# A change to a kernel

A Trainium2 kernel in Tile. Each change is traced through the code before it is run; then its result is given, and at the end why.

## The inputs

From the reference program:

~~~python
kernel_name = 'mk_perceiver_d1_seqx_r4_3a2d67'
~~~

The reference program's inputs, by name, type and shape:

~~~text
x: float32 [64, 64, 256]
ctx_1024: float32 [64, 256, 256]
L0_xattn_Wq: float32 [256, 256]
L0_xattn_bq: float32 [256]
L0_xattn_Wk: float32 [256, 256]
L0_xattn_bk: float32 [256]
L0_xattn_Wv: float32 [256, 256]
L0_xattn_bv: float32 [256]
L0_xattn_Wo: float32 [256, 256]
L0_xattn_bo: float32 [256]
L0_attn_w_qkv: float32 [256, 768]
L0_attn_b_qkv: float32 [768]
L0_attn_w_out: float32 [256, 256]
L0_attn_b_out: float32 [256]
L0_ffn_w_gate: float32 [1024, 256]
L0_ffn_w_up: float32 [1024, 256]
L0_ffn_w_down: float32 [256, 1024]
~~~

## The kernel

This version passes the check below.

~~~python
from contextlib import ExitStack
import concourse.bass as bass
import concourse.tile as tile
from concourse import mybir
from concourse._compat import with_exitstack
F32 = mybir.dt.float32
BF16 = mybir.dt.bfloat16
AF = mybir.ActivationFunctionType
ALU = mybir.AluOpType
AX = mybir.AxisListType
PSUM = bass.MemoryType.PSUM
P = 128
D = 256
H = 16
E = D // H
KC = D // P
NJ = P // (2 * E)
B = 64
T = 64
S = 256
SC = S // P
G = 8
NG = B // G
NT = G * T
NI = NT // P
FF = 1024
FC = FF // P
MAGIC = 12582912.0
NEG = -3.0e38
EPS = 1e-5
@with_exitstack
def tile_perceiver(ctx: ExitStack, tc: tile.TileContext, a: dict, out: bass.AP):
    nc = tc.nc
    order = ctx.enter_context(ExitStack())
    const = ctx.enter_context(tc.tile_pool(name="const", bufs=1))
    io = ctx.enter_context(tc.tile_pool(name="io", bufs=3))
    act = ctx.enter_context(tc.tile_pool(name="act", bufs=2))
    att = ctx.enter_context(tc.tile_pool(name="att", bufs=2))
    small = ctx.enter_context(tc.tile_pool(name="small", bufs=4))
    ps_sc = ctx.enter_context(tc.tile_pool(name="ps_sc", bufs=1, space=PSUM))
    ps_mm = ctx.enter_context(tc.tile_pool(name="ps_mm", bufs=4, space=PSUM))
    def mm_tile(name, dtype=F32):
        return ps_mm.tile([P, 512 if dtype == F32 else 1024], dtype, tag="mm", name=name)
    def constant(name, dtype=F32, eng=None):
        src = a[name]
        t = const.tile(list(src.shape), dtype, name=name)
        (eng or nc.scalar).dma_start(t, src)
        return t
    def load_x(g):
        t = io.tile([P, NI, D], F32, tag="x", name=f"x_{g}", bufs=4)
        nc.sync.dma_start(t, a["x"][g])
        return t
    def load_ctx(bp):
        t = io.tile([P, KC, 2 * S], F32, tag="cT", name=f"cT_{bp}", bufs=2)
        nc.sync.dma_start(t, a["ctx"][bp])
        return t
    cTs = {0: load_ctx(0)}
    wT = {n: constant("w" + n, eng=nc.sync) for n in "kv"}
    bkc = constant("bk_c")
    xs = {0: load_x(0)}
    ident = constant("ident")
    wT["q"] = constant("wq", eng=nc.sync)
    par = constant("par")
    qpar = constant("qpar")
    bqc, bqkc = constant("bq_c"), constant("bqk_c")
    bqc, bqkc = constant("bq_c"), constant("bqk_c")
    sel = constant("sel", BF16)
    cTs[1] = load_ctx(1)
    wT["o"] = constant("wo", eng=nc.sync)
    causal = constant("causal")
    bvc, bv2c = constant("bv_c"), constant("bv2_c")
    brow = att.tile([P, 2, D], F32, tag="PT", name="brow")
    for i, name in enumerate(("bo_r", "bo2_r")):
        nc.scalar.dma_start(brow[:, i, :], a[name])
    xs[1] = load_x(1)
    wqkv = constant("wqkv", eng=nc.sync)
    wout = constant("wout", eng=nc.sync)
    ident16 = const.tile([P, P], BF16, name="ident16")
    nc.vector.tensor_copy(ident16, ident)
    magic = const.tile([P, 1], F32, name="magic")
    nc.gpsimd.memset(magic, MAGIC)
    mhalf = const.tile([P, NI], F32, name="mhalf")
    nc.gpsimd.memset(mhalf, -0.5)
    ones = const.tile([P, P], F32, name="ones")
    nc.gpsimd.memset(ones, 1.0)
    def query_bias(col, name):
        t = const.tile([P, KC, 2], F32, name=name)
        for hg in range(KC):
            nc.vector.tensor_scalar(t[:, hg, :], qpar, col[:, hg:hg + 1], None, ALU.mult)
        return t
    bqm, bqm2 = query_bias(bqc, "bqm"), query_bias(bqkc, "bqm2")
    def out_bias(w, vcol, brow, name):
        rep = att.tile([P, KC, P], F32, tag="PS", name=f"rep_{name}")
        nc.vector.tensor_copy(rep, vcol.unsqueeze(2).to_broadcast([P, KC, P]))
        pm = mm_tile(f"ob_{name}")
        for kc in range(KC):
            nc.tensor.matmul(pm[:, 0:D], rep[:, kc, :], w[:, kc, :], start=(kc == 0),
                             stop=(kc == KC - 1))
        t = const.tile([P, D], F32, name=name)
        nc.vector.tensor_tensor(t, pm[:, 0:D], brow, ALU.add)
        return t
    msl = []
    for i in range(2):
        t = const.tile([P, NJ, 32], BF16, name=f"msl_{i}")
        nc.gpsimd.memset(t, 0.0)
        msl.append(t)
    def load_quantised(name, ni, no, eng):
        raw = att.tile([P, ni, no], F32, tag="PT", name=f"wffn_{name}")
        eng.dma_start(raw, a["w" + name])
        flat = raw.rearrange("p c d -> p (c d)")
        part = small.tile([P, 1], F32, tag="wpart", name=f"wpart_{name}")
        nc.vector.tensor_reduce(part, flat, AX.X, ALU.add, apply_absolute_value=True)
        total = mm_tile(f"wtotal_{name}")
        nc.tensor.matmul(total[:, 0:1], ones, part, start=True, stop=True)
        unit = const.tile([P, 1], F32, name=f"unit_{name}")
        nc.vector.tensor_scalar(unit, total[:, 0:1], 1.0 / (P * ni * no), EPS, ALU.mult, ALU.max)
        scale = small.tile([P, 1], F32, tag="wscale", name=f"wscale_{name}")
        nc.vector.reciprocal(scale, unit)
        nc.vector.tensor_scalar(flat, flat, scale, MAGIC, ALU.mult, ALU.add)
        nc.vector.tensor_scalar(flat, flat, MAGIC + 1.0, MAGIC - 1.0, ALU.min, ALU.max)
        t = const.tile([P, ni, no], BF16, name=f"wq_{name}")
        nc.gpsimd.tensor_scalar(t.rearrange("p c d -> p (c d)"), flat, MAGIC, None, ALU.subtract)
        return t, unit
    def ln_stats(src, name, mv, tiles):
        for i in tiles:
            st = small.tile([P, 6], F32, tag="st", name=f"st_{name}_{i}")
            nc.vector.bn_stats(st, src[:, i, :])
            nc.vector.bn_aggr(mv[:, i, :], st)
    def ln_rstd(mv, name):
        var = small.tile([P, NI], F32, tag="var", name=f"var_{name}")
        nc.gpsimd.tensor_scalar(var, mv[:, :, 1], EPS, None, ALU.add)
        y = small.tile([P, NI], F32, tag="rstd", name=f"rstd_{name}")
        nc.gpsimd.tensor_tensor(y, var, mhalf, ALU.pow)
        t = small.tile([P, NI], F32, tag="newton", name=f"newton_{name}")
        nc.gpsimd.tensor_tensor(t, y, y, ALU.mult)
        nc.gpsimd.tensor_tensor(t, t, var, ALU.mult)
        nc.gpsimd.tensor_scalar(t, t, -0.5, 1.5, ALU.mult, ALU.add)
        nc.gpsimd.tensor_tensor(y, y, t, ALU.mult)
        return y
    def ln_apply(src, mv, y, name):
        xn = act.tile([P, NI, D], F32, tag="xn", name=f"xn_{name}", bufs=2)
        for i in range(NI):
            nc.vector.tensor_scalar(xn[:, i, :], src[:, i, :], mv[:, i, 0:1], y[:, i:i + 1],
                                    ALU.subtract, ALU.mult)
        return xn
    def moments(name):
        return small.tile([P, NI, 2], F32, tag="mv", name=f"mv_{name}")
    def transposed(src, name, t, kc):
        pt = mm_tile(f"tp_{name}_{kc}")
        for i in range(NI):
            nc.tensor.transpose(pt[:, i * P:(i + 1) * P], src[:, i, kc * P:(kc + 1) * P], ident)
        nc.scalar.copy(t[:, kc, :], pt)
    def features(w, c0, src, name):
        pm = mm_tile(name)
        for kc in range(KC):
            nc.tensor.matmul(pm, w[:, kc, c0:c0 + P], src[:, kc, :], start=(kc == 0),
                             stop=(kc == KC - 1))
        return pm
    def queries(w, bias, xnT, name, qm, hg):
        pm = features(w, hg * P, xnT, f"q_{name}_{hg}")
        for h in range(2):
            nc.scalar.activation(qm[:, hg, :, h, :], pm.rearrange("p (b q) -> p b q", q=T),
                                 AF.Identity, bias=bias[:, hg, h:h + 1], scale=qpar[:, h:h + 1])
    def keys(w, c0, bias, src, name, kT, hg):
        pm = features(w, c0 + hg * P, src, f"k_{name}_{hg}")
        nc.scalar.activation(kT[:, hg, :], pm, AF.Identity, bias=bias)
    def values(w, c0, src, name, v, i0):
        pm = mm_tile(f"v_{name}_{i0}")
        for i in range(2):
            for kc in range(KC):
                nc.tensor.matmul(pm[:, i * D:(i + 1) * D],
                                 src[:, kc, (i0 + i) * P:(i0 + i + 1) * P],
                                 w[:, kc, c0:c0 + D], start=(kc == 0), stop=(kc == KC - 1))
        nc.scalar.copy(v[:, i0:i0 + 2, :], pm.rearrange("p (i d) -> p i d", d=D))
    def add_projected(w, yT, xg, name, i):
        pm = mm_tile(f"o_{name}_{i}")
        for kc in range(KC):
            nc.tensor.matmul(pm[:, 0:D], yT[:, kc, i * P:(i + 1) * P], w[:, kc, :], start=(kc == 0),
                             stop=(kc == KC - 1))
        later.append((0.5, lambda: nc.vector.tensor_tensor(xg[:, i, :], pm[:, 0:D], xg[:, i, :],
                                                           ALU.add)))
    def add_bias(xg, bias, i0):
        nc.gpsimd.tensor_tensor(xg[:, i0:i0 + 2, :], xg[:, i0:i0 + 2, :],
                                bias.unsqueeze(1).to_broadcast([P, 2, D]), ALU.add)
    def scores_max(n, qm, kT):
        sc = ps_sc.tile([P, NJ, 512], F32, tag="sc", name=f"sc_{n}")
        b, k0 = n % G, (n % 2) * S
        for hg in range(KC):
            for j in range(NJ):
                r = slice(2 * E * j, 2 * E * (j + 1))
                nc.tensor.matmul(sc[:, j, hg * S:(hg + 1) * S],
                                 qm[r, hg, b, :, :].rearrange("p h q -> p (h q)"),
                                 kT[r, hg, k0:k0 + S], start=True, stop=True)
        nm = small.tile([P, NJ, KC], F32, tag="nm", name=f"nm_{n}")
        nc.vector.tensor_reduce(nm, sc.rearrange("p j (c s) -> p j c s", s=S), AX.X, ALU.max,
                                negate=True)
        ms = msl[n % 2]
        nc.vector.tensor_copy(ms[:, :, 0:KC], nm)
        nc.vector.tensor_tensor(nm, nm, ms[:, :, 0:KC], ALU.subtract)
        nc.vector.tensor_copy(ms[:, :, KC:2 * KC], nm)
        nc.vector.tensor_tensor(ms[:, :, 2 * KC:3 * KC], nm, ms[:, :, KC:2 * KC], ALU.subtract)
        return ms
    def max_rows(n, ms):
        pt = mm_tile(f"mtp_{n}", BF16)
        nc.tensor.transpose(pt[:, 0:P], ms.rearrange("p j s -> p (j s)"), ident16)
        mT = small.tile([P, P], BF16, tag="mT", name=f"mT_{n}", bufs=2)
        nc.scalar.copy(mT, pt[:, 0:P])
        return mT
    def probabilities(n, qm, kT, mT):
        b, k0 = n % G, (n % 2) * S
        sc = ps_sc.tile([P, NJ, 512], F32, tag="sc", name=f"scT_{n}")
        for hg in range(KC):
            for j in range(NJ):
                r = slice(2 * E * j, 2 * E * (j + 1))
                nc.tensor.matmul(sc[:, j, hg * S:(hg + 1) * S], sel[r, hg, :],
                                 mT[r, :].unsqueeze(1).to_broadcast([2 * E, SC, P]),
                                 start=True, stop=False, skip_group_check=True)
            for c in range(SC):
                for j in range(NJ):
                    r = slice(2 * E * j, 2 * E * (j + 1))
                    o = hg * S + c * P
                    nc.tensor.matmul(sc[:, j, o:o + P], kT[r, hg, k0 + c * P:k0 + (c + 1) * P],
                                     qm[r, hg, b, :, :].rearrange("p h q -> p (h q)"),
                                     start=False, stop=True, skip_group_check=True)
        pT = att.tile([P, NJ, KC, SC, P], F32, tag="PT", name=f"PT_{n}")
        pS = att.tile([P, NJ, KC, P], F32, tag="PS", name=f"PS_{n}")
        for j in range(0, NJ, 2):
            nc.scalar.activation(pT[:, j:j + 2].rearrange("p j c k n -> p j (c k n)"), sc[:, j:j + 2, :],
                                 AF.Exp)
            nc.gpsimd.tensor_tensor(pS[:, j:j + 2], pT[:, j:j + 2, :, 0, :], pT[:, j:j + 2, :, 1, :],
                                    ALU.add)
        return pT, pS
    def cross_av(n, pT, pS, v, yT):
        av = mm_tile(f"av_{n}")
        for hg in range(KC):
            for c in range(SC):
                for j in range(NJ):
                    d0 = hg * P + 2 * E * j
                    nc.tensor.matmul(av[2 * E * j:2 * E * (j + 1), hg * P:(hg + 1) * P],
                                     v[:, (n % 2) * SC + c, d0:d0 + 2 * E], pT[:, j, hg, c, :],
                                     start=(c == 0), stop=(c == SC - 1))
        for hg in range(KC):
            for j in range(NJ):
                nc.tensor.matmul(av[2 * E * j:2 * E * (j + 1), D + hg * P:D + (hg + 1) * P],
                                 ones[:, 0:2 * E], pS[:, j, hg, :], start=True, stop=True)
        a4 = av.rearrange("p (c h q) -> p c h q", h=2, q=T)
        t = small.tile([P, 2 * KC, T], F32, tag="keep", name=f"keep_{n}", bufs=2)
        nc.scalar.activation(t, a4[:, :, 0, :], AF.Copy, scale=par[:, 0:1])
        later.append((1.4, lambda: cross_out(n, a4, t, yT)))
    def cross_out(n, a4, t, yT):
        nc.vector.scalar_tensor_tensor(t, a4[:, :, 1, :], par[:, 1:2], t, ALU.mult, ALU.add)
        nc.vector.reciprocal(t[:, KC:, :], t[:, KC:, :])
        b = n % G
        nc.vector.tensor_tensor(yT[:, :, b * T:(b + 1) * T], t[:, 0:KC, :], t[:, KC:, :], ALU.mult)
    def later_stats(src, name, mv, tiles):
        later.append((0.6 * len(tiles), lambda: ln_stats(src, name, mv, tiles)))
    def self_attention(g, xg, yTa):
        nm = f"s{g}"
        d, s, pTs = {}, {}, {}
        def add_cross(i):
            if not i:
                d["mv"] = moments(nm)
            add_projected(wT["o"], yTa, xg, f"a{g}", i)
            later_stats(xg, nm, d["mv"], (i,))
        def root():
            d["y"] = ln_rstd(d["mv"], nm)
        def norm():
            d["xn"] = ln_apply(xg, d["mv"], d["y"], nm)
        def turn(kc):
            if not kc:
                d["xnT"] = act.tile([P, KC, NT], F32, tag="xnT", name=f"xnT_{nm}")
            transposed(d["xn"], nm, d["xnT"], kc)
        def query(hg):
            if not hg:
                d["qm"] = act.tile([P, KC, G, 2, T], F32, tag="sqm", name=f"sqm_{g}", bufs=1)
            queries(wqkv, bqm2, d["xnT"], nm, d["qm"], hg)
        def key(hg):
            if not hg:
                d["kT"] = act.tile([P, KC, NT], F32, tag="skT", name=f"skT_{g}", bufs=1)
            keys(wqkv, D, bqkc[:, KC + hg:KC + hg + 1], d["xnT"], nm, d["kT"], hg)
        def value(i0):
            if not i0:
                d["v"] = act.tile([P, NI, D], F32, tag="sv", name=f"sv_{g}", bufs=1)
            values(wqkv, 2 * D, d["xnT"], nm, d["v"], i0)
        def scores(hg, j0):
            scs = [mm_tile(f"ssc_{g}_{hg}_{j0 + i}") for i in range(2)]
            for b in range(G):
                for h in range(2):
                    for i in range(2):
                        r = slice(2 * E * (j0 + i), 2 * E * (j0 + i + 1))
                        nc.tensor.matmul(scs[i][h * T:(h + 1) * T, b * T:(b + 1) * T],
                                         d["qm"][r, hg, b, h, :], d["kT"][r, hg, b * T:(b + 1) * T],
                                         start=True, stop=True)
            for i in range(2):
                later.append((1.4, lambda i=i: masked(hg, j0 + i, scs[i])))
        def masked(hg, j, sc):
            k = f"{nm}_{hg}_{j}"
            t = s[hg, j] = att.tile([P, G, T], F32, tag="s", name=f"s_{k}", bufs=4)
            nc.vector.tensor_tensor(t, sc.rearrange("p (b k) -> p b k", k=T),
                                    causal.unsqueeze(1).to_broadcast([P, G, T]), ALU.add)
            mx = small.tile([P, G], F32, tag="smax", name=f"smax_{k}")
            nc.vector.tensor_reduce(mx, t, AX.X, ALU.max)
            nc.gpsimd.tensor_tensor(t, t, mx.unsqueeze(2).to_broadcast([P, G, T]), ALU.subtract)
        def exps(hg, j0):
            for j in (j0, j0 + 1):
                nc.scalar.activation(s[hg, j], s[hg, j], AF.Exp)
        def normalise(hg, j0):
            for j in (j0, j0 + 1):
                later.append((0.85, lambda j=j: divided(hg, j)))
        def divided(hg, j):
            t = s[hg, j]
            tot = small.tile([P, G], F32, tag="stot", name=f"stot_{nm}_{hg}_{j}")
            nc.vector.reduce_sum(tot, t, axis=AX.X)
            nc.vector.reciprocal(tot, tot)
            nc.gpsimd.tensor_tensor(t, t, tot.unsqueeze(2).to_broadcast([P, G, T]), ALU.mult)
        def transpose(hg, j0):
            for j in (j0, j0 + 1):
                t = s.pop((hg, j))
                pt = mm_tile(f"stp_{g}_{hg}_{j}")
                for bp in range(G // 2):
                    nc.tensor.transpose(pt[:, bp * P:(bp + 1) * P],
                                        t[:, 2 * bp:2 * bp + 2, :].rearrange("p b k -> p (b k)"),
                                        ident)
                pT = pTs[hg, j] = att.tile([P, G // 2, P], F32, tag="spT", name=f"spT_{g}_{hg}_{j}",
                                           bufs=4)
                nc.scalar.copy(pT.rearrange("p b n -> p (b n)"), pt)
        def product(hg):
            if not hg:
                d["yT"] = act.tile([P, KC, NT], F32, tag="yT", name=f"yT_{nm}", bufs=3)
            av = [mm_tile(f"sav_{g}_{hg}_{bl}") for bl in range(2)]
            for bp in range(G // 2):
                for bl in range(2):
                    r = slice(bl * T, (bl + 1) * T)
                    for j in range(NJ):
                        d0 = hg * P + 2 * E * j
                        nc.tensor.matmul(av[bl][2 * E * j:2 * E * (j + 1), bp * P:(bp + 1) * P],
                                         d["v"][r, bp, d0:d0 + 2 * E], pTs[hg, j][r, bp, :], start=True,
                                         stop=True)
            for bl in range(2):
                a4 = av[bl].rearrange("p (bp h q) -> p bp h q", h=2, q=T)
                t = small.tile([P, G // 2, T], F32, tag="skeep", name=f"skeep_{g}_{hg}_{bl}", bufs=2)
                nc.scalar.activation(t, a4[:, :, 0, :], AF.Copy, scale=par[:, 0:1])
                later.append((0.5, lambda bl=bl, a4=a4, t=t: keep(hg, bl, a4, t)))
        def keep(hg, bl, a4, t):
            y4 = d["yT"][:, hg, :].rearrange("p (bp bl q) -> p bp bl q", bl=2, q=T)
            nc.vector.scalar_tensor_tensor(y4[:, :, bl, :], a4[:, :, 1, :], par[:, 1:2], t, ALU.mult,
                                           ALU.add)
        def add_self(i):
            if not i:
                mvs[g] = moments(f"f{g}")
            add_projected(wout, d["yT"], xg, nm, i)
            later_stats(xg, f"f{g}", mvs[g], (i,))
        def step(pe, lag, *calls):
            return pe, lag, lambda: [f(*k) for f, *k in calls]
        return [
            *(step(True, 1, (add_cross, i)) for i in range(NI)), step(False, 1, (root,)),
            step(False, 2, (norm,)), step(True, 1, (turn, 0)), step(True, 1, (turn, 1)),
            step(True, 1, (query, 0)),
            step(True, 1, (key, 0)), step(True, 1, (query, 1)), step(True, 1, (key, 1)),
            step(True, 1, (scores, 0, 0)), step(True, 1, (value, 0)), step(True, 1, (scores, 0, 2)),
            step(True, 1, (value, 2), (exps, 0, 0)), step(False, 1, (normalise, 0, 0), (exps, 0, 2)),
            step(True, 2, (transpose, 0, 0), (normalise, 0, 2)), step(True, 1, (scores, 1, 0)),
            step(True, 1, (transpose, 0, 2)), step(True, 1, (scores, 1, 2)),
            step(True, 1, (product, 0), (exps, 1, 0)), step(False, 1, (normalise, 1, 0), (exps, 1, 2)),
            step(True, 2, (transpose, 1, 0), (normalise, 1, 2)), step(False, 1, (add_bias, xg, bo2_r, 0)),
            step(True, 1, (transpose, 1, 2)), step(True, 1, (product, 1), (add_bias, xg, bo2_r, 2)),
            *(step(True, 1, (add_self, i)) for i in range(NI))]
    def row_scale(src, name):
        k = src.shape[1]
        amax = small.tile([P, k], F32, tag=f"amax{k}", name=f"amax_{name}")
        nc.vector.tensor_reduce(amax, src, AX.X, ALU.max, apply_absolute_value=True)
        nc.vector.tensor_scalar(amax, amax, EPS, None, ALU.max)
        scale = small.tile([P, k], F32, tag=f"qscale{k}", name=f"qscale_{name}")
        nc.vector.reciprocal(scale, amax)
        nc.vector.tensor_scalar(scale, scale, 127.0, None, ALU.mult)
        unit = small.tile([P, k], F32, tag=f"qunit{k}", name=f"qunit_{name}")
        nc.vector.tensor_scalar(unit, amax, 1.0 / 127.0, None, ALU.mult)
        return scale, unit
    def ffn(g, xg):
        nm = f"f{g}"
        d, h, hqs, units, scs = {}, {}, {}, {}, {}
        def root():
            d["mv"] = mvs.pop(g)
            d["y"] = ln_rstd(d["mv"], nm)
        def norm():
            d["xn"] = ln_apply(xg, d["mv"], d["y"], nm)
        def row_scales():
            later.append((2.3, scale_rows))
        def scale_rows():
            scale, unit = row_scale(d["xn"], f"x{g}")
            u = d["u"] = small.tile([P, 2, NI], F32, tag="units", name=f"units_{g}", bufs=2)
            nc.vector.tensor_scalar(u[:, 0, :], unit, g_unit, None, ALU.mult)
            nc.vector.tensor_scalar(u[:, 1, :], unit, u_unit, None, ALU.mult)
            for i in range(NI):
                nc.vector.tensor_scalar(d["xn"][:, i, :], d["xn"][:, i, :], scale[:, i:i + 1], MAGIC,
                                        ALU.mult, ALU.add)
        def round_rows():
            d["q"] = act.tile([P, NI, D], BF16, tag="q", name=f"q_{nm}", bufs=1)
            nc.vector.tensor_scalar(d["q"], d["xn"], MAGIC, 127.0, ALU.subtract, ALU.min)
        def turn_rows():
            pt = mm_tile(f"qtp_{nm}", BF16)
            for i in range(NI):
                for kc in range(KC):
                    o = (i * KC + kc) * P
                    nc.tensor.transpose(pt[:, o:o + P], d["q"][:, i, kc * P:(kc + 1) * P], ident16)
            qT = d["qT"] = act.tile([P, NI, KC, P], BF16, tag="qT", name=f"qT_{nm}", bufs=1)
            nc.scalar.copy(qT.rearrange("p i k n -> p (i k n)"), pt)
        def gate_up(i, n0):
            gate, up = mm_tile(f"gate_{nm}_{i}_{n0}"), mm_tile(f"up_{nm}_{i}_{n0}")
            for w, pm in ((wg, gate), (wu, up)):
                for kc in range(KC):
                    nc.tensor.matmul(pm, d["qT"][:, i, kc, :], w[:, kc, n0:n0 + 512],
                                     start=(kc == 0), stop=(kc == KC - 1))
            if not n0:
                h[i] = act.tile([P, 1, FF], F32, tag="h", name=f"h_{nm}_{i}")
            sl = act.tile([P, 512], F32, tag="silu", name=f"silu_{nm}_{i}_{n0}")
            nc.scalar.activation(sl, gate, AF.Silu, scale=d["u"][:, 0, i:i + 1])
            later.append((0.75, lambda: nc.vector.scalar_tensor_tensor(
                h[i][:, 0, n0:n0 + 512], up, d["u"][:, 1, i:i + 1], sl, ALU.mult, ALU.mult)))
        def scale_hidden(i):
            scs[i], units[i] = row_scale(h[i], f"h{nm}_{i}")
            nc.vector.tensor_tensor(units[i], units[i], d_unit, ALU.mult)
        def round_hidden(i):
            nc.scalar.activation(h[i], h[i], AF.Identity, scale=scs[i], bias=magic)
            later.append((0.8, lambda: subtract(i)))
        def subtract(i):
            hq = hqs[i] = act.tile([P, FF], BF16, tag="hq", name=f"hq_{nm}_{i}", bufs=1)
            nc.vector.tensor_scalar(hq, h[i][:, 0, :], MAGIC, 127.0, ALU.subtract, ALU.min)
        def turn_hidden(i):
            pt = mm_tile(f"hqtp_{nm}_{i}", BF16)
            for k in range(FC):
                nc.tensor.transpose(pt[:, k * P:(k + 1) * P], hqs[i][:, k * P:(k + 1) * P], ident16)
            t = hqs[i] = act.tile([P, FC, P], BF16, tag="hqT", name=f"hqT_{nm}_{i}")
            nc.scalar.copy(t.rearrange("p k n -> p (k n)"), pt)
        def down(i):
            pm = mm_tile(f"down_{nm}_{i}")
            for k in range(FC):
                nc.tensor.matmul(pm[:, 0:D], hqs[i][:, k, :], wd[:, k, :], start=(k == 0),
                                 stop=(k == FC - 1))
            later.append((0.5, lambda: nc.vector.scalar_tensor_tensor(
                xg[:, i, :], pm[:, 0:D], units[i], xg[:, i, :], ALU.mult, ALU.add)))
        def first_half(i):
            if i >= 2 and i - 2 < NI:
                round_hidden(i - 2)
            if i < NI:
                gate_up(i, 0)
            if i >= 3:
                down(i - 3)
        def second_half(i):
            if i < NI:
                gate_up(i, 512)
            if 0 < i <= NI:
                later.append((2.1, lambda: scale_hidden(i - 1)))
            if i >= 2:
                turn_hidden(i - 2)
        def store():
            nc.gpsimd.dma_start(out[g], xg)
        steps = [(False, 1, root), (False, 2, norm), (False, 1, row_scales), (False, 2, round_rows),
                 (True, 1, turn_rows)]
        for i in range(NI + 3):
            steps.append((True, 1, lambda i=i: first_half(i)))
            if i < NI + 2:
                steps.append((True, 1, lambda i=i: second_half(i)))
        return steps + [(False, 1, store)]
    LEFT = 4
    streams = [[], []]
    count = [1, 1]
    ready = [0, 0]
    place = [0]
    later = []
    owner = [None]
    def flush(us=1e9):
        while later and us > 0:
            t, f = later.pop(0)
            us -= t
            f()
    def run(k):
        if any(o == k for o in owner[1:]):
            flush()
            del owner[1:]
        _, _, f = streams[k].pop(0)
        had = len(later)
        f()
        if len(later) > had:
            owner.append(k)
        if streams[k]:
            ready[k] = place[0] + streams[k][0][1]
    def fill():
        place[0] += 1
        able = [k for k in range(2) if len(streams[k]) > LEFT * k and ready[k] <= place[0]]
        for k in list(able):
            if not streams[k][0][0]:
                run(k)
                if not streams[k] or ready[k] > place[0] or not streams[k][0][0]:
                    able.remove(k)
        if able:
            run(max(able, key=lambda k: (not k and len(streams[0]) > count[0] - NI,
                                         len(streams[k]) / count[k] - 0.25 * k)))
    def finish(k):
        flush()
        while streams[k]:
            run(k)
            flush()
    def begin(k, steps):
        if not streams[k]:
            ready[k] = place[0]
        streams[k] += steps
        count[k] = len(steps)
    mvs = {}
    qms, kTs, vs, yTs = {}, {}, {}, {}
    def prepare(g):
        nm = f"a{g}"
        mv = moments(nm)
        for i0 in range(0, NI, 2):
            later_stats(xs[g], nm, mv, (i0, i0 + 1))
        yield
        y = ln_rstd(mv, nm)
        yield
        xn = ln_apply(xs[g], mv, y, nm)
        yield
        xnT = act.tile([P, KC, NT], F32, tag="xnT", name=f"xnT_{nm}")
        for kc in range(KC):
            transposed(xn, nm, xnT, kc)
        qms[g] = act.tile([P, KC, G, 2, T], F32, tag="qm", name=f"qm_{g}")
        yTs[g] = act.tile([P, KC, NT], F32, tag="yT", name=f"yT_a{g}", bufs=3)
        yield
        for hg in range(KC):
            queries(wT["q"], bqm, xnT, nm, qms[g], hg)
            if g:
                add_bias(xs[g], bo_r, 2 * hg)
            yield
    def project(bp, half):
        if half == 0:
            kTs[bp] = att.tile([P, KC, 2 * S], F32, tag="kT", name=f"kT_{bp}")
        if half < 2:
            keys(wT["k"], 0, bkc[:, half:half + 1], cTs[bp], f"a{bp}", kTs[bp], half)
        if half == 2:
            vs[bp] = att.tile([P, 2 * SC, D], F32, tag="v", name=f"v_{bp}")
        if half >= 2:
            values(wT["v"], 0, cTs[bp], f"a{bp}", vs[bp], 2 * (half - 2))
        if half == 3 and bp + 2 < B // 2:
            cTs[bp + 2] = load_ctx(bp + 2)
    order.enter_context(tc.manual_schedule(engines={
        mybir.EngineType.PE, mybir.EngineType.Activation, mybir.EngineType.DVE,
        mybir.EngineType.Pool}))
    first = prepare(0)
    for _ in range(3):
        next(first)
        flush()
    for half in range(4):
        project(0, half)
    for _ in first:
        pass
    ms = scores_max(0, qms[0], kTs[0])
    bo_r = out_bias(wT["o"], bvc, brow[:, 0, :], "bo_r1")
    ahead = iter(())
    for n in range(B):
        g, b, bp = n // G, n % G, n // 2
        mT = max_rows(n, ms)
        flush()
        if b == 0 and g:
            finish(0)
            begin(0, self_attention(g - 1, xs[g - 1], yTs[g - 1]))
            if g > 1:
                begin(1, ffn(g - 2, xs[g - 2]))
        fill()
        if b == 2:
            next(ahead, None)
        flush()
        pT, pS = probabilities(n, qms[g], kTs[bp], mT)
        fill()
        flush()
        if bp + 1 < B // 2:
            project(bp + 1, 2 * (n % 2))
        fill()
        flush()
        if n + 1 < B:
            ms = scores_max(n + 1, qms[(n + 1) // G], kTs[(n + 1) // 2])
        cross_av(n, pT, pS, vs[bp], yTs[g])
        next(ahead, None)
        fill()
        if bp + 1 < B // 2:
            project(bp + 1, 2 * (n % 2) + 1)
        fill()
        if b == 1 and g + 1 < NG:
            if g > 2:
                while len(streams[1]) > count[1]:
                    run(1)
            if g:
                xs[g + 1] = load_x(g + 1)
            ahead = prepare(g + 1)
        if n == 0:
            bo2_r = out_bias(wout, bv2c, brow[:, 1, :], "bo_r2")
        elif n == 1:
            for i0 in range(0, NI, 2):
                add_bias(xs[0], bo_r, i0)
        elif n == 2:
            wg, g_unit = load_quantised("gate", KC, FF, nc.sync)
        elif n == 4:
            wu, u_unit = load_quantised("up", KC, FF, nc.sync)
        elif n == 6:
            wd, d_unit = load_quantised("down", FC, D, nc.sync)
    finish(0)
    begin(0, self_attention(NG - 1, xs[NG - 1], yTs[NG - 1]))
    begin(1, ffn(NG - 2, xs[NG - 2]))
    while streams[0]:
        fill()
        flush()
    begin(1, ffn(NG - 1, xs[NG - 1]))
    finish(1)
    order.close()
def _layouts(inputs):
    import ml_dtypes
    import numpy as np
    def f(name):
        return np.asarray(inputs[name], dtype=np.float32)
    def tiles(w):
        return w.reshape(w.shape[0] // P, P, w.shape[1]).transpose(1, 0, 2)
    def column(v):
        return v.reshape(-1, P).T
    def row(v):
        return np.broadcast_to(v, (P, v.shape[0]))
    bqkv = f("L0_attn_b_qkv")
    first = (np.arange(P) // E) % 2 == 0
    par = np.stack([first, ~first], 1).astype(np.float32)
    slot = np.arange(P) % 32
    sel = np.stack([(slot < 3 * KC) & (slot % KC == hg) for hg in range(KC)], 1)
    q = np.arange(P) % T
    r = {
        "x": f("x").reshape(NG, NI, P, D).transpose(0, 2, 1, 3),
        "ctx": f("ctx_1024").reshape(B // 2, 2 * S, KC, P).transpose(0, 3, 2, 1),
        "ident": np.eye(P, dtype=np.float32),
        "par": par,
        "qpar": par * E ** -0.5,
        "sel": np.broadcast_to(sel[:, :, None], (P, KC, P)).astype(ml_dtypes.bfloat16),
        "causal": np.where(np.arange(T)[None, :] <= q[:, None], 0.0, NEG).astype(np.float32),
        "bq_c": column(f("L0_xattn_bq")), "bk_c": column(f("L0_xattn_bk")),
        "bv_c": column(f("L0_xattn_bv")), "bo_r": row(f("L0_xattn_bo")),
        "bqk_c": column(bqkv[:2 * D]), "bv2_c": column(bqkv[2 * D:]),
        "bo2_r": row(f("L0_attn_b_out")),
        "wqkv": tiles(f("L0_attn_w_qkv")), "wout": tiles(f("L0_attn_w_out")),
        "wgate": tiles(f("L0_ffn_w_gate").T), "wup": tiles(f("L0_ffn_w_up").T),
        "wdown": tiles(f("L0_ffn_w_down").T),
    }
    for n in "qkvo":
        r["w" + n] = tiles(f("L0_xattn_W" + n).T)
    return {k: np.ascontiguousarray(v) for k, v in r.items()}
def kernel(**inputs):
    import concourse.bacc as _bacc
    import concourse.tile as _tile
    from concourse import mybir as _mybir
    from concourse.bass_utils import run_bass_kernel_spmd as _run
    nc = _bacc.Bacc("TRN2", target_bir_lowering=False, num_devices=1)
    arrays, args = {}, {}
    for name, arr in _layouts(inputs).items():
        arrays[f"in_{name}_dram"] = arr
        args[name] = nc.dram_tensor(f"in_{name}_dram", arr.shape, _mybir.dt.from_np(arr.dtype),
                                    kind="ExternalInput").ap()
    out = nc.dram_tensor("out_0_dram", (NG, P, NI, D), F32, kind="ExternalOutput").ap()
    with _tile.TileContext(nc) as tc:
        tile_perceiver(tc, args, out)
    r = _run(nc, [arrays], core_ids=[0])
    got = r.results[0]["out_0_dram"].reshape(NG, P, NI, D)
    return got.transpose(0, 2, 1, 3).reshape(B, T, D)
~~~

## The check

Each version is built for the chip and then run in the instruction-level simulator with its race detector on. The run must end, and the outputs must be finite and agree with the reference within bounds. A version can fail by a data race, a semaphore race, a deadlock, NaN or inf, wrong values, a read of memory that it has not written, or a refusal by the build. The simulator fills memory that was never written with NaN and refuses most reads of bytes that still belong to an earlier tile. Tile gives a tile its slot at its first write; tiles of one tag take their slots in the order in which the code first writes them, while other ready work may be reordered; a deadlock over slots is found when the kernel is built.

## Change 1, to the kernel above

~~~diff
--- before.py
+++ after.py
@@ -177,8 +177,7 @@
         for kc in range(KC):
             nc.tensor.matmul(pm[:, 0:D], yT[:, kc, i * P:(i + 1) * P], w[:, kc, :], start=(kc == 0),
                              stop=(kc == KC - 1))
-        later.append((0.5, lambda: nc.vector.tensor_tensor(xg[:, i, :], pm[:, 0:D], xg[:, i, :],
-                                                           ALU.add)))
+        leave(0, lambda: nc.vector.tensor_tensor(xg[:, i, :], pm[:, 0:D], xg[:, i, :], ALU.add))
     def add_bias(xg, bias, i0):
         nc.gpsimd.tensor_tensor(xg[:, i0:i0 + 2, :], xg[:, i0:i0 + 2, :],
                                 bias.unsqueeze(1).to_broadcast([P, 2, D]), ALU.add)
@@ -246,14 +245,14 @@
         a4 = av.rearrange("p (c h q) -> p c h q", h=2, q=T)
         t = small.tile([P, 2 * KC, T], F32, tag="keep", name=f"keep_{n}", bufs=2)
         nc.scalar.activation(t, a4[:, :, 0, :], AF.Copy, scale=par[:, 0:1])
-        later.append((1.4, lambda: cross_out(n, a4, t, yT)))
+        leave(1, lambda: cross_out(n, a4, t, yT))
     def cross_out(n, a4, t, yT):
         nc.vector.scalar_tensor_tensor(t, a4[:, :, 1, :], par[:, 1:2], t, ALU.mult, ALU.add)
         nc.vector.reciprocal(t[:, KC:, :], t[:, KC:, :])
         b = n % G
         nc.vector.tensor_tensor(yT[:, :, b * T:(b + 1) * T], t[:, 0:KC, :], t[:, KC:, :], ALU.mult)
     def later_stats(src, name, mv, tiles):
-        later.append((0.6 * len(tiles), lambda: ln_stats(src, name, mv, tiles)))
+        leave(0, lambda: ln_stats(src, name, mv, tiles))
     def self_attention(g, xg, yTa):
         nm = f"s{g}"
         d, s, pTs = {}, {}, {}
@@ -292,7 +291,7 @@
                                          d["qm"][r, hg, b, h, :], d["kT"][r, hg, b * T:(b + 1) * T],
                                          start=True, stop=True)
             for i in range(2):
-                later.append((1.4, lambda i=i: masked(hg, j0 + i, scs[i])))
+                leave(0, lambda i=i: masked(hg, j0 + i, scs[i]))
         def masked(hg, j, sc):
             k = f"{nm}_{hg}_{j}"
             t = s[hg, j] = att.tile([P, G, T], F32, tag="s", name=f"s_{k}", bufs=4)
@@ -306,7 +305,7 @@
                 nc.scalar.activation(s[hg, j], s[hg, j], AF.Exp)
         def normalise(hg, j0):
             for j in (j0, j0 + 1):
-                later.append((0.85, lambda j=j: divided(hg, j)))
+                leave(1, lambda j=j: divided(hg, j))
         def divided(hg, j):
             t = s[hg, j]
             tot = small.tile([P, G], F32, tag="stot", name=f"stot_{nm}_{hg}_{j}")
@@ -340,7 +339,7 @@
                 a4 = av[bl].rearrange("p (bp h q) -> p bp h q", h=2, q=T)
                 t = small.tile([P, G // 2, T], F32, tag="skeep", name=f"skeep_{g}_{hg}_{bl}", bufs=2)
                 nc.scalar.activation(t, a4[:, :, 0, :], AF.Copy, scale=par[:, 0:1])
-                later.append((0.5, lambda bl=bl, a4=a4, t=t: keep(hg, bl, a4, t)))
+                leave(1, lambda bl=bl, a4=a4, t=t: keep(hg, bl, a4, t))
         def keep(hg, bl, a4, t):
             y4 = d["yT"][:, hg, :].rearrange("p (bp bl q) -> p bp bl q", bl=2, q=T)
             nc.vector.scalar_tensor_tensor(y4[:, :, bl, :], a4[:, :, 1, :], par[:, 1:2], t, ALU.mult,
@@ -359,11 +358,11 @@
             step(True, 1, (key, 0)), step(True, 1, (query, 1)), step(True, 1, (key, 1)),
             step(True, 1, (scores, 0, 0)), step(True, 1, (value, 0)), step(True, 1, (scores, 0, 2)),
             step(True, 1, (value, 2), (exps, 0, 0)), step(False, 1, (normalise, 0, 0), (exps, 0, 2)),
-            step(True, 2, (transpose, 0, 0), (normalise, 0, 2)), step(True, 1, (scores, 1, 0)),
-            step(True, 1, (transpose, 0, 2)), step(True, 1, (scores, 1, 2)),
+            step(True, 3, (transpose, 0, 0), (normalise, 0, 2)), step(True, 1, (scores, 1, 0)),
+            step(True, 2, (transpose, 0, 2)), step(True, 1, (scores, 1, 2)),
             step(True, 1, (product, 0), (exps, 1, 0)), step(False, 1, (normalise, 1, 0), (exps, 1, 2)),
-            step(True, 2, (transpose, 1, 0), (normalise, 1, 2)), step(False, 1, (add_bias, xg, bo2_r, 0)),
-            step(True, 1, (transpose, 1, 2)), step(True, 1, (product, 1), (add_bias, xg, bo2_r, 2)),
+            step(True, 3, (transpose, 1, 0), (normalise, 1, 2)), step(False, 1, (add_bias, xg, bo2_r, 0)),
+            step(True, 2, (transpose, 1, 2)), step(True, 1, (product, 1), (add_bias, xg, bo2_r, 2)),
             *(step(True, 1, (add_self, i)) for i in range(NI))]
     def row_scale(src, name):
         k = src.shape[1]
@@ -385,7 +384,7 @@
         def norm():
             d["xn"] = ln_apply(xg, d["mv"], d["y"], nm)
         def row_scales():
-            later.append((2.3, scale_rows))
+            leave(0, scale_rows)
         def scale_rows():
             scale, unit = row_scale(d["xn"], f"x{g}")
             u = d["u"] = small.tile([P, 2, NI], F32, tag="units", name=f"units_{g}", bufs=2)
@@ -415,14 +414,13 @@
                 h[i] = act.tile([P, 1, FF], F32, tag="h", name=f"h_{nm}_{i}")
             sl = act.tile([P, 512], F32, tag="silu", name=f"silu_{nm}_{i}_{n0}")
             nc.scalar.activation(sl, gate, AF.Silu, scale=d["u"][:, 0, i:i + 1])
-            later.append((0.75, lambda: nc.vector.scalar_tensor_tensor(
-                h[i][:, 0, n0:n0 + 512], up, d["u"][:, 1, i:i + 1], sl, ALU.mult, ALU.mult)))
+            leave(1, lambda: nc.vector.scalar_tensor_tensor(
+                h[i][:, 0, n0:n0 + 512], up, d["u"][:, 1, i:i + 1], sl, ALU.mult, ALU.mult))
         def scale_hidden(i):
             scs[i], units[i] = row_scale(h[i], f"h{nm}_{i}")
             nc.vector.tensor_tensor(units[i], units[i], d_unit, ALU.mult)
-        def round_hidden(i):
+        def scale_up(i):
             nc.scalar.activation(h[i], h[i], AF.Identity, scale=scs[i], bias=magic)
-            later.append((0.8, lambda: subtract(i)))
         def subtract(i):
             hq = hqs[i] = act.tile([P, FF], BF16, tag="hq", name=f"hq_{nm}_{i}", bufs=1)
             nc.vector.tensor_scalar(hq, h[i][:, 0, :], MAGIC, 127.0, ALU.subtract, ALU.min)
@@ -437,30 +435,30 @@
             for k in range(FC):
                 nc.tensor.matmul(pm[:, 0:D], hqs[i][:, k, :], wd[:, k, :], start=(k == 0),
                                  stop=(k == FC - 1))
-            later.append((0.5, lambda: nc.vector.scalar_tensor_tensor(
-                xg[:, i, :], pm[:, 0:D], units[i], xg[:, i, :], ALU.mult, ALU.add)))
+            leave(0, lambda: nc.vector.scalar_tensor_tensor(
+                xg[:, i, :], pm[:, 0:D], units[i], xg[:, i, :], ALU.mult, ALU.add))
         def first_half(i):
+            if i >= 3:
+                turn_hidden(i - 3)
             if i >= 2 and i - 2 < NI:
-                round_hidden(i - 2)
+                scale_up(i - 2)
             if i < NI:
                 gate_up(i, 0)
-            if i >= 3:
-                down(i - 3)
         def second_half(i):
             if i < NI:
                 gate_up(i, 512)
+            if i >= 3:
+                down(i - 3)
+            if i >= 2 and i - 2 < NI:
+                leave(0, lambda: subtract(i - 2))
             if 0 < i <= NI:
-                later.append((2.1, lambda: scale_hidden(i - 1)))
-            if i >= 2:
-                turn_hidden(i - 2)
+                leave(0, lambda: scale_hidden(i - 1))
         def store():
             nc.gpsimd.dma_start(out[g], xg)
         steps = [(False, 1, root), (False, 2, norm), (False, 1, row_scales), (False, 2, round_rows),
                  (True, 1, turn_rows)]
         for i in range(NI + 3):
-            steps.append((True, 1, lambda i=i: first_half(i)))
-            if i < NI + 2:
-                steps.append((True, 1, lambda i=i: second_half(i)))
+            steps += [(True, 1, lambda i=i: first_half(i)), (True, 1, lambda i=i: second_half(i))]
         return steps + [(False, 1, store)]
     LEFT = 4
     streams = [[], []]
@@ -469,24 +467,29 @@
     place = [0]
     later = []
     owner = [None]
-    def flush(us=1e9):
-        while later and us > 0:
-            t, f = later.pop(0)
-            us -= t
+    clock = [0]
+    def leave(delay, f):
+        later.append((clock[0] + delay, owner[0], f))
+    def tick():
+        clock[0] += 1
+        flush()
+    def flush(whose=None):
+        go = [e for e in later if whose == "all" or e[0] <= clock[0] or (whose is not None and
+                                                                        e[1] == whose)]
+        later[:] = [e for e in later if e not in go]
+        for _, _, f in go:
             f()
     def run(k):
-        if any(o == k for o in owner[1:]):
-            flush()
-            del owner[1:]
+        flush(k)
+        owner[0] = k
         _, _, f = streams[k].pop(0)
-        had = len(later)
         f()
-        if len(later) > had:
-            owner.append(k)
+        owner[0] = None
         if streams[k]:
             ready[k] = place[0] + streams[k][0][1]
     def fill():
         place[0] += 1
+        tick()
         able = [k for k in range(2) if len(streams[k]) > LEFT * k and ready[k] <= place[0]]
         for k in list(able):
             if not streams[k][0][0]:
@@ -497,10 +500,10 @@
             run(max(able, key=lambda k: (not k and len(streams[0]) > count[0] - NI,
                                          len(streams[k]) / count[k] - 0.25 * k)))
     def finish(k):
-        flush()
+        flush("all")
         while streams[k]:
             run(k)
-            flush()
+            flush("all")
     def begin(k, steps):
         if not streams[k]:
             ready[k] = place[0]
@@ -511,8 +514,7 @@
     def prepare(g):
         nm = f"a{g}"
         mv = moments(nm)
-        for i0 in range(0, NI, 2):
-            later_stats(xs[g], nm, mv, (i0, i0 + 1))
+        ln_stats(xs[g], nm, mv, range(NI))
         yield
         y = ln_rstd(mv, nm)
         yield
@@ -570,15 +572,19 @@
         pT, pS = probabilities(n, qms[g], kTs[bp], mT)
         fill()
         flush()
+        tick()
         if bp + 1 < B // 2:
             project(bp + 1, 2 * (n % 2))
         fill()
         flush()
         if n + 1 < B:
             ms = scores_max(n + 1, qms[(n + 1) // G], kTs[(n + 1) // 2])
+        tick()
         cross_av(n, pT, pS, vs[bp], yTs[g])
+        tick()
         next(ahead, None)
         fill()
+        tick()
         if bp + 1 < B // 2:
             project(bp + 1, 2 * (n % 2) + 1)
         fill()
~~~

### Trace

1. The hunks, in order.
- `add_projected`: the add into `xg` becomes `leave(0, ...)`; it reads an `mm` PSUM tile.
- `cross_av`: `cross_out` becomes `leave(1, ...)`; it touches `av`, `keep` and `yT`.
- `later_stats` and `masked` go to delay 0; `divided` and `keep` go to delay 1.
- Self-attention step lags change, 2 to 3 and 1 to 2, for the transposes.
- `scale_rows` goes to delay 0; the gate/up product, which writes `h` and reads `up` and `silu`, goes to delay 1.
- `round_hidden` is split: `scale_up` only does the activation, and `subtract` is left separately.
- `first_half` and `second_half` are rearranged: `turn_hidden(i - 3)` opens the first half, while `down(i - 3)` and `subtract(i - 2)` sit in the second half after `gate_up(i, 512)`. Tags touched: `h`, `hq`, `hqT`, `mm`.
- The step list always holds both halves, for i up to NI + 2.
- `leave`, `tick`, `flush(whose)` and `run` replace the FIFO and the owner list.
- `finish` uses `flush("all")`.
- `prepare` calls `ln_stats` at once.
- The main loop gains four `tick()` calls.

2. Queue mechanics. `leave` stores `(clock[0] + delay, owner[0], f)`. A plain `flush()` takes entries with `e[0] <= clock[0]`; `run(k)` first does `flush(k)`, which takes everything of stream k whatever its due time. Can a later step of a stream miss a result that an earlier step deferred? No: `e[1] == whose` covers it, and k = 0 is handled because the test is `whose is not None`. Main-loop entries carry owner None and go by clock alone. No deferred function calls `leave` itself, so none gets a wrong owner.

3. Main-loop entries. `cross_av` leaves `cross_out` at clock + 1, and the next line is `tick()`, which raises the clock and flushes. So `yT` is written in the same trip, before `add_cross` reads it after `finish(0)` at the next b = 0. The statistics in `prepare` read `xs[g]` before `ln_rstd`; `moments` is followed directly by `ln_stats`. Both close.

4. Self-attention. `masked(0, 0)` and `masked(0, 1)` are left by `scores(0, 0)` and emitted by the next `run(0)`; `exps(0, 0)` comes later. `divided(0, 0)` has delay 1, but `run(0)` emits it before `transpose(0, 0)`. Tag `s` has 4 slots: the fifth and sixth tiles are written by `masked(1, 0)` and `masked(1, 1)`, after `transpose(0, 0)` has popped and read tiles (0,0) and (0,1). In `add_cross`, the add and the statistics both have delay 0, so list order keeps the add first. The longer lags only space the steps.

5. The `mm` tag, 4 slots. Worst case is a second half run by the last `fill()` of a trip: `gate`, `up`, `down`, then `mtp` from `max_rows`, which makes four. The readers of `gate` and `mtp` are emitted at once on ScalarE. `flush()` emits the reader of `down`, and the tick of the next `fill()` emits the reader of `up` before another step allocates. In the other positions a `tick()` stands before `project` or `cross_av`. The count by itself fits.

6. The `hq` chain. `subtract(i - 2)` is left in `second_half(i)` and emitted no later than the start of the next stream 1 step, `first_half(i + 1)`, which calls `turn_hidden(i - 2)`. That reads `hqs[i - 2]` after its write and then replaces it with `hqT`; `down(i - 2)` in `second_half(i + 1)` reads `hqT`. With `bufs=1`, `hq` of i − 2 is first written after the transposes of i − 3 in `first_half(i)`. This closes.

7. Names and end of range. For i = 4, 5, 6, `scale_up(i - 2)` is guarded by `i - 2 < NI`, so it handles 2 and 3; `subtract` has the same guard; `turn_hidden(3)` and `down(3)` run at i = 6. `scs[i - 2]` comes from `scale_hidden(i - 2)`, left in `second_half(i - 1)`. All names exist in time.

8. The `h` tag. `h[i] = act.tile([P, 1, FF], F32, tag="h", ...)` has no own `bufs`, so the pool's `bufs=2` applies. The first write of `h[i]` is the deferred `scalar_tensor_tensor` of `gate_up(i, 0)`, on VectorE. The last read of `h[i - 2]` is `subtract(i - 2)`, `nc.vector.tensor_scalar(hq, h[i][:, 0, :], ...)`, also on VectorE. Which is emitted first?
- i = 0: `h[0]` is written and takes slot A.
- i = 1: `h[1]` is written and takes slot B. `scale_hidden(0)` is left in `second_half(1)`.
- `first_half(2)`: `scale_up(0)` rewrites `h[0]` on ScalarE. `gate_up(2, 0)` creates `h[2]` and leaves its product at delay 1.
- Between the steps, a tick or the `flush(1)` in `run(1)` emits that product, the first write of `h[2]`.
- `second_half(2)`: only now does `leave(0, lambda: subtract(i - 2))` register `subtract(0)`. It is emitted later still.

9. Does something release slot A earlier? The accesses of `h[0]` are its two products, `row_scale`, `scale_up(0)` and `subtract(0)`, and a tile is released only after all its accessors. So slot A waits for `subtract(0)`, and slot B waits for `subtract(1)`, left only in `second_half(3)`. The first write of `h[2]` therefore needs a slot that only a later VectorE instruction can free.

10. Could `subtract(0)` be moved ahead, being otherwise ready? The kernel body runs inside `tc.manual_schedule(engines={... DVE ...})`, entered as `order` and closed at the end, which names VectorE among the engines held in the written order. The Trainium skill (PSUM Partial Sum Buffer) also gives VectorE's queue as strict FIFO, so the chip would not pass the blocked product either. In the version before the change, `round_hidden(i - 2)` queued `subtract` before `gate_up(i, 0)` queued its product, and the FIFO `later` kept that order, so two slots sufficed. The new order needs three.

11. Is the path always reached? `begin(1, ffn(g - 2, ...))` first occurs at g = 2, n = 16, and NI = 4 makes i = 2 happen in every FFN. The result does not depend on which `fill()` runs the step, since `run(1)` flushes stream 1 before `second_half(2)` in all cases.

12. Weighing. Queue ownership, `mm` counts, `hq` and the attention chain all close. The `h` rotation does not: the first write of `h[2]` waits for the slot of `h[0]`, whose last reader stands behind it on the same ordered engine. This is a certain cycle, met at the first FFN's third tile. The forecast is a deadlock over slots, found when the kernel is built, before any value could be wrong.

Verdict before the run: it deadlocks (chance of passing: 4 in 100).

### Result

The version deadlocked.

~~~text
DeadlockException: Deadlock detected!
Tile x_4_4118 (needed by I-4119, InstDMACopy from kernel.py::51) is waiting for a slot of tag 'x' of pool 'io' (bufs=4); all of that tag's slots are held by x_0_84, x_1_117, x_2_1328, x_3_2635.
Tile cT_13_3455 (needed by I-3456, InstDMACopy from kernel.py::55) is waiting for a slot of tag 'cT' of pool 'io' (bufs=2); all of that tag's slots are held by cT_11_2627, cT_12_2992.
Tile h_f0_2_3337 (needed by I-3348, InstTensorScalarPtr from kernel.py::417) is waiting for a slot of tag 'h' of pool 'act' (bufs=2); all of that tag's slots are held by h_f0_0_2915, h_f0_1_3000.
If the tiles on a line above must be live at the same time, raise bufs= for their tag or give some of them another tag.
  line 666, in kernel: with _tile.TileContext(nc) as tc:
~~~

## Trying a fix

Steps 8 to 10 already found the cycle: `h_f0_2_3337`, needed by I-3348 on VectorE, waits while `h_f0_0_2915` and `h_f0_1_3000` hold both slots of `h`. The `x` and `cT` lines are likely its backlog. `subtract(i - 2)` must be queued before the product of `gate_up(i, 0)`; a third buffer would cost 4 KiB per partition.

~~~diff
--- before.py
+++ after.py
@@ -443,4 +443,5 @@
             if i >= 2 and i - 2 < NI:
                 scale_up(i - 2)
+                leave(1, lambda: subtract(i - 2))
             if i < NI:
                 gate_up(i, 0)
@@ -450,6 +451,4 @@
             if i >= 3:
                 down(i - 3)
-            if i >= 2 and i - 2 < NI:
-                leave(0, lambda: subtract(i - 2))
             if 0 < i <= NI:
                 leave(0, lambda: scale_hidden(i - 1))
~~~

`subtract(i - 2)` and the first product of `h[i]` now share owner and due time, with the subtraction first in the list, so every flush frees the slot before asking for it. `hq` stays safe: `turn_hidden(i - 3)` opens that half, and `turn_hidden(i - 2)` follows the flush of the next steps. No space is added. The remaining risk is a hidden rotation fault, perhaps in `xn` or `mm`, since the changed step counts shift positions. Chance of passing: 87 in 100.

The patched version passed the check.

The run confirms that queueing `subtract(i - 2)` before the product of `gate_up(i, 0)` ends the deadlock, that no hidden rotation fault follows and, though it was not run on a chip, that the values hold. The patch cures the fault for the check. It gives up the place of `subtract` in the second half. `bufs=3` for `h` is another place to mend, but whether it fits in SBUF was not tested.

## Why change 1 failed

The deciding rule comes from the stated check and the code: a tile takes its slot at its first write, and `manual_schedule` fixes VectorE's order, so the last reader of the old tile has to be emitted ahead of the write that reuses its slot. Before the change, `round_hidden(i - 2)` ran ahead of `gate_up(i, 0)`, and the FIFO `later` kept that order.

On a chip. The build stops while the instructions are being ordered, so no program exists and nothing reaches a chip.

The trace in hindsight. Step 8 decided it, by setting the first write of `h[2]` against the last read of `h[0]`. Step 9 excluded an earlier release, and step 10 excluded reordering on VectorE. Step 11 placed the fault in the first FFN, which the message bears out. The message does not test the `mm` count of step 5 or the `hq` chain of step 6. The patched version passes with the same queue, ticks and lags, which supports steps 2 to 5. Step 6 traced a place of `subtract` that the patch moves, so that exact order was not run to an end.

To carry over. When deferred instructions are re-queued under a manual schedule, compare, for each tag with few slots, where the last reader of the old tile is emitted against the first write of the tile that reuses its slot. On one ordered engine the last access of the old tile, read or write, must come first. Where the two are on different engines, check that the last access does not itself wait, through other instructions, for that write.
